# A change to a kernel

A Trainium2 kernel in raw Bass. Each change is traced through the code before it is run; then its result is given, and at the end why.

## The inputs

From the reference program:

~~~python
kernel_name = 'mk_vit_tower_d2_tok_img768_r4_58d432'
~~~

The reference program's inputs, by name, type and shape:

~~~text
x: float32 [64, 3, 224, 224]
L0_tok_W: float32 [192, 768]
L0_tok_b: float32 [192]
L0_attn_ln_w: float32 [192]
L0_attn_w_comp: float32 [192, 128]
L0_attn_w_qkv: float32 [128, 576]
L0_attn_w_reso: float32 [128, 48]
L0_attn_qn_w: float32 [16]
L0_attn_kn_w: float32 [16]
L0_attn_w_outgate: float32 [128, 192]
L0_attn_head_decay: float32 [12]
L0_attn_temperature: float32 [1]
L0_attn_w_proj: float32 [192, 192]
L0_attn_memn_w: float32 [192]
L0_attn_ffn_ln_w: float32 [192]
L0_attn_w1: float32 [192, 512]
L0_attn_w2: float32 [192, 512]
L0_attn_w3: float32 [512, 192]
L0_ffn_ln1_g: float32 [192]
L0_ffn_ln1_b: float32 [192]
L0_ffn_W1: float32 [768, 192]
L0_ffn_b1: float32 [768]
L0_ffn_ln2_g: float32 [768]
L0_ffn_ln2_b: float32 [768]
L0_ffn_W2: float32 [192, 768]
L0_ffn_b2: float32 [192]
L0_ffn_sparsity: float32 []
L1_attn_Wq: float32 [192, 192]
L1_attn_bq: float32 [192]
L1_attn_Wk: float32 [192, 192]
L1_attn_bk: float32 [192]
L1_attn_Wv: float32 [192, 192]
L1_attn_bv: float32 [192]
L1_attn_Wout: float32 [192, 192]
L1_attn_bout: float32 [192]
L1_ffn_w1: float32 [768, 192]
L1_ffn_b1: float32 [768]
L1_ffn_alpha_w1: float32 [768]
L1_ffn_alpha_a1: float32 [192]
L1_ffn_w2: float32 [192, 768]
L1_ffn_b2: float32 [192]
L1_ffn_alpha_w2: float32 [192]
L1_ffn_alpha_a2: float32 [768]
~~~

## The kernel

This version passes the check below. Parts that the changes do not touch are left out, as marked.

~~~python
from contextlib import ExitStack
import numpy as np
import concourse.bass as bass
from concourse import mybir
F32 = mybir.dt.float32
BF16 = mybir.dt.bfloat16
I32 = mybir.dt.int32
ALU = mybir.AluOpType
ACT = mybir.ActivationFunctionType
X = mybir.AxisListType.X
IMAGES, CHANNELS, SIDE, GRID = 64, 3, 224, 14
PATCH = SIDE // GRID
TOKENS = GRID * GRID
D = 192
KT = 2
KP = D // KT
# ... lines 17 to 24 left out
HJ = HID // 128
HG = H // 4
EPS_LN, EPS_RMS = 1e-5, 1e-6
ROUND = 1.5 * 2.0 ** 23
QN, QP = -8.0, 7.0
N_W = D * HID
TILES = IMAGES * TOKENS // 128
GROUP, GROUP_C, GROUP_P = 448, 4, 112
GROUPS = IMAGES * TOKENS // GROUP
def reuse(eng, done, n, bufs=2):
    if isinstance(n, int) and n <= bufs:
        return
    eng.wait_ge(done, n - bufs)
def landed(n, buf, dmas=1):
    return (n + (1 - buf)) * (8 * dmas)
class Steps:
    def __init__(self, sem):
        self.sem, self.count = sem, 0
    def begin(self, eng):
        eng.sem_clear(self.sem)
        self.count = 0
# ... lines 46 to 50 left out
    def link(self, eng, ins):
        self.mark(ins)
        self.wait(eng)
def pipeline(eng, items, stages, body):
    first = stages + 1
    end = items - (items - first) % 2
    def peeled(step):
        body(*[(step - k + 1, (step - k) % 2) if 0 <= step - k < items else None for k in range(stages)])
    for step in range(first):
        peeled(step)
    with eng.Fori(first, end - 1, 2) as it:
        for u in range(2):
            body(*[(eng.snap(it + (u - k + 1)), (first + u - k) % 2) for k in range(stages)])
    for step in range(end, items + stages - 1):
        peeled(step)
# ... lines 66 to 93 left out
        def sb(name, shape, dt=F32):
            return ctx.enter_context(nc.sbuf_tensor(name, shape, dt))
# ... lines 96 to 107 left out
def phase_a(nc, t, dst, bank, sem, stored, quant):
    with ExitStack() as ctx:
        def sb(name, shape, dt=F32):
            return ctx.enter_context(nc.sbuf_tensor("a_" + name, shape, dt))
        def s(name):
            return sem("a_" + name)
        C = 2
        ident = sb("ident", [128, 128])
# ... lines 116 to 140 left out
        stats = sb("stats", [CH, C, 6])
        mv = sb("mv", [CH, 2, C, 2])
# ... lines 143 to 194 left out
        xt_p = bank[1][:KP, 0:KT * TOKENS].rearrange("p (k n) -> p k n", k=KT)
# ... lines 196 to 206 left out
        xt_done = s("xn_transposed")
        xt_copied = s("xn_t_ready")
# ... lines 209 to 214 left out
        scaled = s("qk_scales")
# ... lines 216 to 249 left out
        down_done = s("down_done")
# ... lines 251 to 259 left out
        loads = [
            (ident[:], t["ident"]), (w_tok[:], t["w_tok"]), (b_tok[:], t["tok_b"].partition_broadcast(CH)),
# ... lines 262 to 277 left out
        def _(sp):
            with nc.allow_non_contiguous_dma(reason="small vectors by row"):
                for to, of in loads:
                    sp.dma_start(to, of).then_inc(constants, 16)
            def body(s0, s1, s2, s3, s4):
                if s0:
                    n, p = s0
                    reuse(sp, tok_done, n)
                    sp.dma_start(pixels[:, p], t["pixels"][n - 1]).then_inc(pixels_in[p], 16)
                if s4:
                    n, p = s4
                    sp.wait_ge(hn_ready, n)
                    sp.dma_start(dst[n - 1].rearrange("(c p) d -> p c d", c=C), h_new[:, p]).then_inc(stored[p], 16)
            pipeline(sp, IMAGES, 5, body)
            for p in range(2):
                sp.wait_ge(stored[p], 8 * IMAGES)
        @block.tensor
        def _(pe):
            def transpose4(to, of):
                for c in range(C):
                    for k in range(KT):
                        last = pe.transpose(to[:, k, c * CH:(c + 1) * CH], of[:, c, k * KP:(k + 1) * KP],
                                            ident[:CH, :CH])
# ... lines 301 to 327 left out
            def body(s0, s1, s2, s3):
# ... lines 329 to 341 left out
                if s1:
                    n, p = s1
                    pe.wait_ge(xt_copied, n)
# ... lines 345 to 390 left out
                if s2:
                    n, p = s2
                    pe.wait_ge(o_ready, n)
                    transpose4(xt_p, o).then_inc(ot_done, 1)
# ... lines 395 to 412 left out
                if s0:
                    n, p = s0
                    pe.wait_ge(xn_ready, n * 2)
                    transpose4(xt_p, xn).then_inc(xt_done, 1)
                if s1:
# ... lines 418 to 420 left out
                    for c in range(C):
                        pe.wait_ge(qkf_ready, (n - 1) * 2 + c + 1)
                        for part, to in enumerate((qt_p[c], kt_p[c])):
                            for g in range(HG):
                                last = pe.transpose(to[:, g * CH:(g + 1) * CH],
                                                    qk_f[:, p, c, part * H + 4 * g:part * H + 4 * g + 4, :]
                                                    .rearrange("p a b -> p (a b)"), ident[:CH, :CH])
                            last.then_inc(qkt_done, 1)
                if s3:
# ... lines 430 to 440 left out
                    last.then_inc(down_done, 1)
                if s2:
                    n, p = s2
                    pe.wait_ge(xf_ready, n)
                    if s0:
                        pe.wait_ge(xt_copied, s0[0])
                    transpose4(xt_p, xf).then_inc(xft_done, 1)
            pe.wait_ge(prepped, 2)
            pipeline(pe, IMAGES, 4, body)
        @block.scalar
        def _(act):
# ... lines 452 to 467 left out
            def body(s0, s1, s2, s3):
# ... lines 469 to 491 left out
                if s2:
                    act.wait_ge(ot_done, s2[0])
                    nc.scalar.copy(o_t[:], xt_p).then_inc(ot_copied, 1)
# ... lines 495 to 509 left out
                if s0:
                    n, p = s0
                    act.wait_ge(xt_done, n)
                    nc.scalar.copy(xn_t[:], xt_p).then_inc(xt_copied, 1)
# ... lines 514 to 530 left out
                if s2:
                    act.wait_ge(xft_done, s2[0])
                    nc.scalar.copy(xf_t[:], xt_p).then_inc(xft_copied, 1)
            pipeline(act, IMAGES, 4, body)
        @block.gpsimd
        def _(pool):
            ts, tt = nc.gpsimd.tensor_scalar, nc.gpsimd.tensor_tensor
            def body(s0, s1, s2, s3):
                link = lambda ins: steps_p.link(pool, ins)
                steps_p.begin(pool)
                if s1:
                    n, p = s1
                    for c in range(C):
                        last = ts(x0[:, p, c, :], h[:, p, c, :], mv[:, p, c, 0:1], r_ln[:, p, c:c + 1],
                                  ALU.subtract, ALU.mult)
                    link(last)
                    tt(h_x0[:, p], h[:, p], x0[:, p], ALU.add).then_inc(hx0_ready, 1)
                if s0:
                    n, p = s0
                    pool.wait_ge(mv_ready, n)
                    var, r, rr = mv[:, p, :, 1], r_ln[:, p], r_rms[:, p]
# ... lines 552 to 559 left out
                G = [gate[:, i, :] for i in range(10)]
                if s1:
                    n, p = s1
                    pool.wait_ge(act_read, n * 2)
                    link(tt(G[1], f[:, :, 1], f[:, :, 3], ALU.subtract))
                    link(ts(G[0], f[:, :, 0], 0.5, 0.5, ALU.mult, ALU.add))
                    link(ts(G[2], f[:, :, 2], 0.5, 0.5, ALU.mult, ALU.add))
                    link(tt(G[0], G[0], G[2], ALU.mult))
                    link(tt(G[1], G[1], G[1], ALU.mult))
                    link(ts(G[1], G[1], float((np.pi / 4) ** 2), 0.0, ALU.mult, ALU.add))
                    link(tt(G[2], G[1], G[1], ALU.mult))
                    for q in range(4):
                        link(ts(G[3 + q], G[1], COS[2 * q + 1], COS[2 * q], ALU.mult, ALU.add))
# ... lines 573 to 586 left out
                if s1:
                    cos_part(s1[0], 1)
                    for q in (2, 1, 0):
                        link(tt(G[6], G[6], G[2], ALU.mult))
                        link(tt(G[6], G[6], G[3 + q], ALU.add))
# ... lines 592 to 598 left out
                if s1:
                    n, p = s1
                    link(tt(G[6], G[6], G[6], ALU.mult))
                    link(ts(G[6], G[6], 2.0, -1.0, ALU.mult, ALU.add))
                    tt(G[7], G[6], G[0], ALU.mult).then_inc(amp_ready, 1)
                    pool.wait_ge(base_tanhed, n)
                    link(tt(G[8], G[8], eps[:CH, 3, :], ALU.mult))
                    link(ts(G[8], G[8], 0.5, 0.95, ALU.add, ALU.min))
                    link(ts(G[8], G[8], 0.05, 1.0, ALU.max, ALU.mult))
                    link(tt(G[9], G[8], key_w[:].rearrange("p c h -> p (c h)"), ALU.mult))
                    reuse(pool, pv_done, n)
                    for c in range(C):
                        last = tt(v_f[:, p, c, :, 0:DH], v_raw[:, c],
                                  G[9][:, c * H:(c + 1) * H].unsqueeze(2).broadcast_to([CH, H, DH]), ALU.mult)
# ... lines 613 to 624 left out
            pipeline(pool, IMAGES, 4, body)
        @block.vector
        def _(dve):
# ... lines 628 to 668 left out
            prep(tt(rank[:, 1:2], rank[:, 1:2], rank[:, 2:3], ALU.subtract))
            prep(tt(rank[:, 2:3], rank[:, 0:1], rank[:, 1:2], ALU.subtract))
# ... lines 671 to 686 left out
            def norm_x(n, p, c):
                dve.wait_ge(ln_scaled, n)
                ts(xn[:, c, :], h[:, p, c, :], mv[:, p, c, 0:1], r_both[:, p, c:c + 1],
                   ALU.subtract, ALU.mult).then_inc(xn_ready, 1)
            def body(s0, s1, s2, s3):
                link = lambda ins: steps_v.link(dve, ins)
                steps_v.begin(dve)
# ... lines 694 to 709 left out
                if s0:
                    n, p = s0
                    dve.wait_ge(h_ready, n)
                    for c in range(C):
                        last = nc.vector.bn_stats(stats[:, c, :], h[:, p, c, :])
                    link(last)
                    for c in range(C):
                        last = nc.vector.bn_aggr(mv[:, p, c, :], stats[:, c, :])
# ... lines 718 to 730 left out
                if s1:
# ... lines 732 to 734 left out
                    r, half = qk_r[:, 0, :], qk_r[:, 1, :]
# ... lines 736 to 746 left out
                if s1:
                    steps_v.wait(dve)
                    for step in range(3):
                        link(tt(half, ms, r, ALU.mult))
                        steps_v.mark(stt(half, half, -0.5, r, ALU.mult, ALU.mult))
# ... lines 752 to 756 left out
                        link(stt(r, half, 1.5, r, ALU.add, ALU.mult))
# ... lines 758 to 806 left out
                if s3:
# ... lines 808 to 814 left out
                    dve.wait_ge(down_done, n)
# ... lines 816 to 819 left out
            pipeline(dve, IMAGES, 4, body)
def phase_b(nc, t, src, dst, bank, sem, arrived, stored, quant):
    with ExitStack() as ctx:
        def sb(name, shape, dt=F32):
            return ctx.enter_context(nc.sbuf_tensor("b_" + name, shape, dt))
# ... lines 825 to 827 left out
        ident = sb("ident", [128, 128])
# ... lines 829 to 845 left out
        h_in = sb("h_in", [128, 2, D])
        stats = sb("stats", [128, 6])
        mv = sb("mv", [128, 2, 2])
# ... lines 849 to 874 left out
        front_v = Steps(s("ln1_steps_on_vector"))
        middle_v = Steps(s("ln2_steps_on_vector"))
        mv_ready = s("ln1_stats")
        r_ready = s("ln1_scale")
# ... lines 879 to 891 left out
        down_done = s("down_done")
# ... lines 893 to 897 left out
        loads = [
            (ident[:], t["ident"]), (w1[:], t["f_w1"]), (w2[:], t["f_w2"]),
# ... lines 900 to 908 left out
        def _(sp):
            with nc.allow_non_contiguous_dma(reason="small vectors by row"):
                for to, of in loads:
                    sp.dma_start(to, of).then_inc(constants, 16)
            for p in range(2):
                sp.wait_ge(arrived[p], 8 * IMAGES)
            def body(s0, s1, s2, s3):
                if s0:
                    n, p = s0
                    reuse(sp, y_ready, n)
                    reuse(sp, hb_ready, n)
                    sp.dma_start(h_in[:, p], src_t[n - 1]).then_inc(h_loaded[p], 16)
                if s3:
                    n, p = s3
                    sp.wait_ge(hn_ready, n)
                    sp.dma_start(dst_t[n - 1], h_new[:, p]).then_inc(stored[p], 16)
            pipeline(sp, TILES, 4, body)
            for p in range(2):
                sp.wait_ge(stored[p], 8 * TILES)
        @block.tensor
        def _(pe):
# ... lines 930 to 932 left out
            for half in range(2):
                for k in range(KT):
                    pe.matmul(up_p[half], beta1[:, k, :], w1[:, k, half * HALF:(half + 1) * HALF],
# ... lines 936 to 940 left out
            def up(n, p, half):
                if not (isinstance(n, int) and n == 1):
                    pe.wait_ge(z_ready, (n - 1) * 2)
                for k in range(KT):
                    last = pe.matmul(up_p[half], y_t[:, p, k, :], w1[:, k, half * HALF:(half + 1) * HALF],
                                     start=(k == 0), stop=(k == KT - 1))
                last.then_inc(up_done, 1)
            def body(s0, s1, s2):
                if s1:
                    pe.wait_ge(yt_copied, s1[0])
                    up(*s1, 0)
                if s2:
                    n, p = s2
                    pe.wait_ge(gn_ready, n)
                    for half in range(2):
                        for j in range(3):
                            at = (half * 3 + j) * 128
                            last = pe.transpose(gt_p[half][:, j * 128:(j + 1) * 128], gn[:, p, at:at + 128], ident[:])
                        last.then_inc(gt_done, 1)
                if s1:
                    up(*s1, 1)
                if s2:
                    n, p = s2
                    pe.wait_ge(gta_copied, n)
                    pe.wait_ge(gtb_copied, n)
                    reuse(pe, hn_ready, n, 1)
                    for j in range(HJ):
                        last = pe.matmul(down_p, g_t[:, j, :], w2[:, j, :], start=(j == 0), stop=(j == HJ - 1))
                    last.then_inc(down_done, 1)
                if s0:
                    n, p = s0
                    pe.wait_ge(y_ready, n)
                    reuse(pe, yt_copied, n, 1)
                    for k in range(KT):
                        last = pe.transpose(yt_p[:, k, :], y[:, p, k * KP:(k + 1) * KP], ident[:])
                    last.then_inc(yt_done, 1)
            pipeline(pe, TILES, 3, body)
        @block.scalar
        def _(act):
            def gelus(n, p, half):
                act.wait_ge(z_ready, (n - 1) * 2 + half + 1)
                hs = slice(half * HALF, (half + 1) * HALF)
                nc.scalar.activation(gelu[:, p, hs], z[:, hs], ACT.Gelu_apprx_tanh).then_inc(gelu_ready, 1)
            def body(s0, s1, s2):
                if s1:
                    n, p = s1
                    reuse(act, gn_ready, n)
                    gelus(n, p, 0)
                if s2:
                    n, p = s2
                    act.wait_ge(gt_done, (n - 1) * 2 + 1)
                    reuse(act, down_done, n, 1)
                    nc.scalar.copy(g_t[:, 0:3, :].rearrange("p j n -> p (j n)"), gt_p[0]).then_inc(gta_copied, 1)
                if s1:
                    gelus(*s1, 1)
                if s0:
                    n, p = s0
                    act.wait_ge(yt_done, n)
                    if not (isinstance(n, int) and n <= 2):
                        act.wait_ge(up_done, (n - 2) * 2)
                    nc.scalar.copy(y_t[:, p], yt_p).then_inc(yt_copied, 1)
            pipeline(act, TILES, 3, body)
        @block.gpsimd
        def _(pool):
# ... lines 1005 to 1011 left out
            def body(s0, s1, s2):
                if s0:
                    n, p = s0
                    steps_p.begin(pool)
                    pool.wait_ge(mv_ready, n)
                    link = lambda ins: steps_p.link(pool, ins)
                    var, R = mv[:, p, 1:2], [r[:, p, i:i + 1] for i in range(4)]
                    link(tt(R[0], var, eps[:], ALU.add))
                    link(tt(R[0], R[0], power[:], ALU.pow))
                    link(tt(R[1], R[0], R[0], ALU.mult))
                    link(tt(R[1], R[1], var, ALU.mult))
                    link(tt(R[1], R[1], eps[:], ALU.add))
                    link(tt(R[2], R[1], power[:], ALU.pow))
                    tt(R[3], R[2], R[0], ALU.mult).then_inc(r_ready, 1)
                if s1:
                    n, p = s1
                    reuse(pool, hn_ready, n)
                    pool.wait_ge(h_loaded[p], landed(n, p))
                    tt(h_b2[:, p], h_in[:, p], b2[:], ALU.add).then_inc(hb_ready, 1)
                    steps_p2.begin(pool)
                    pool.wait_ge(mv2_ready, n)
                    steps_p2.link(pool, tt(r2[:, p], mv2[:, p, 1:2], eps[:], ALU.add))
                    tt(r2[:, p], r2[:, p], power[:], ALU.pow).then_inc(r2_ready, 1)
            pipeline(pool, TILES, 3, body)
        @block.vector
        def _(dve):
            ts, tt, stt = nc.vector.tensor_scalar, nc.vector.tensor_tensor, nc.vector.scalar_tensor_tensor
            prep_v.begin(dve)
# ... lines 1040 to 1067 left out
            for w, low, m, P in ((w1, w1_low, 0, KP), (w2, w2_low, 1, 128)):
                prep(ts(low[:], w[:], th[:P, 4 + m:5 + m], None, ALU.is_lt))
                prep(stt(w[:].rearrange("p a b -> p (a b)"), w[:].rearrange("p a b -> p (a b)"), th[:P, 2 + m:3 + m],
                         low[:].rearrange("p a b -> p (a b)"), ALU.is_gt, ALU.subtract))
                prep(ts(w[:], w[:], scale[:P, m:m + 1], None, ALU.mult))
# ... lines 1073 to 1078 left out
            for half in range(2):
                hs = slice(half * HALF, (half + 1) * HALF)
                prep(tt(b1[:, hs], up_p[half], b1[:, hs], ALU.add))
# ... lines 1082 to 1087 left out
            def bias(n, half):
                hs = slice(half * HALF, (half + 1) * HALF)
                dve.wait_ge(up_done, (n - 1) * 2 + half + 1)
                tt(z[:, hs], up_p[half], b1[:, hs], ALU.add).then_inc(z_ready, 1)
            def body(s0, s1, s2):
                if s0:
                    n, p = s0
                    front_v.begin(dve)
                    dve.wait_ge(h_loaded[p], landed(n, p))
                    front_v.link(dve, nc.vector.bn_stats(stats[:], h_in[:, p]))
                    nc.vector.bn_aggr(mv[:, p, :], stats[:]).then_inc(mv_ready, 1)
                if s1:
                    bias(s1[0], 0)
                if s2:
                    n, p = s2
                    dve.wait_ge(gt_done, n * 2)
                    nc.vector.tensor_copy(g_t[:, 3:6, :].rearrange("p j n -> p (j n)"), gt_p[1]).then_inc(gtb_copied, 1)
                if s0:
                    n, p = s0
                    dve.wait_ge(r_ready, n)
                    ts(y[:, p], h_in[:, p], mv[:, p, 0:1], r[:, p, 3:4], ALU.subtract, ALU.mult).then_inc(y_ready, 1)
                if s1:
                    n, p = s1
                    bias(n, 1)
                    middle_v.begin(dve)
                    for half in range(2):
                        hs = slice(half * HALF, (half + 1) * HALF)
                        dve.wait_ge(gelu_ready, (n - 1) * 2 + half + 1)
                        last = nc.vector.bn_stats(stats2[:, half, :], gelu[:, p, hs])
                    middle_v.link(dve, last)
                    nc.vector.bn_aggr(mv2[:, p, :], stats2[:].rearrange("p a b -> p (a b)")).then_inc(mv2_ready, 1)
                if s2:
                    n, p = s2
                    dve.wait_ge(down_done, n)
                    dve.wait_ge(hb_ready, n)
                    if not (isinstance(n, int) and n <= 2):
                        dve.wait_ge(stored[p], landed(n - 2, p))
                    tt(h_new[:, p], down_p, h_b2[:, p], ALU.add).then_inc(hn_ready, 1)
                if s1:
                    n, p = s1
                    dve.wait_ge(r2_ready, n)
                    ts(gn[:, p], gelu[:, p], mv2[:, p, 0:1], r2[:, p], ALU.subtract, ALU.mult).then_inc(gn_ready, 1)
            pipeline(dve, TILES, 3, body)
def phase_c(nc, t, src, dst, bank, sem, arrived, stored):
    with ExitStack() as ctx:
        def sb(name, shape, dt=F32):
            return ctx.enter_context(nc.sbuf_tensor("c_" + name, shape, dt))
        def s(name):
            return sem("c_" + name)
        S = IMAGES
        B = 2
        PAIRS = H // 2
        ident = sb("ident", [128, 128])
# ... lines 1141 to 1149 left out
        h_in = sb("h_in", [128, 2, D])
        h_res = sb("h_res", [128, 2, D])
        stats = sb("stats", [128, 6])
        mv = sb("mv", [128, 2, 2])
# ... lines 1154 to 1179 left out
        front_v = Steps(s("ln_steps_on_vector"))
        mv_ready = s("ln_stats")
        steps_p = Steps(s("ln_steps_on_gpsimd"))
        r_ready = s("ln_scale")
# ... lines 1184 to 1206 left out
        loads = [
            (ident[:], t["ident"]), (w_q[:], t["w_q"]), (w_k[:], t["w_k"]), (w_v[:], t["w_v"]),
# ... lines 1209 to 1215 left out
        def _(sp):
            with nc.allow_non_contiguous_dma(reason="small vectors by row"):
                for to, of in loads:
                    sp.dma_start(to, of).then_inc(constants, 16)
            for p in range(2):
                sp.wait_ge(arrived[p], 8 * TILES)
            def body(s0, s1, s2, s3, s4):
                if s0:
                    n, p = s0
                    reuse(sp, y_ready, n)
                    for b in range(B):
                        sp.dma_start(h_in[64 * b:64 * b + 64, p], rows_of(src, n, b)).then_inc(h_loaded[p], 16)
                if s2:
                    n, p = s2
                    reuse(sp, hb_ready, n)
                    for b in range(B):
                        sp.dma_start(h_res[64 * b:64 * b + 64, p], rows_of(src, n, b)).then_inc(res_loaded[p], 16)
                if s4:
                    n, p = s4
                    sp.wait_ge(hn_ready, n)
                    for b in range(B):
                        sp.dma_start(rows_of(dst, n, b), h_new[64 * b:64 * b + 64, p]).then_inc(stored[p], 16)
            pipeline(sp, TILES, 5, body)
            for p in range(2):
                sp.wait_ge(stored[p], 16 * TILES)
        @block.tensor
        def _(pe):
# ... lines 1243 to 1251 left out
            def body(s0, s1, s2, s3):
                if s1:
# ... lines 1254 to 1258 left out
                    for k in range(KT):
                        last = pe.transpose(yt_p[:, k, :], y[:, k * KP:(k + 1) * KP], ident[:])
# ... lines 1261 to 1274 left out
                if s3:
                    n, p = s3
                    pe.wait_ge(p_ready, n)
                    for half in range(2):
                        for j in range(3):
                            pair = half * 3 + j
                            last = pe.transpose(pt_p[half][:, j * 128:(j + 1) * 128],
                                                probs[:, p, 2 * pair:2 * pair + 2, :].rearrange("p a b -> p (a b)"),
                                                ident[:])
# ... lines 1284 to 1308 left out
                if s3:
                    n, p = s3
                    pe.wait_ge(a_ready, n)
                    for k in range(KT):
                        last = pe.transpose(yt_p[:, k, :], a[:, k * KP:(k + 1) * KP], ident[:])
# ... lines 1314 to 1324 left out
            pipeline(pe, TILES, 4, body)
        @block.scalar
        def _(act):
            def body(s0, s1, s2, s3):
                if s1:
                    n, p = s1
                    act.wait_ge(yt_done, n)
                    reuse(act, k_done, n)
                    nc.scalar.copy(y_t[:, p], yt_p).then_inc(yt_copied, 1)
                if s3:
                    n, p = s3
                    for half in range(2):
                        act.wait_ge(pt_done, (n - 1) * 2 + half + 1)
                        nc.scalar.copy(p_t[:, 3 * half:3 * half + 3, :].rearrange("p j n -> p (j n)"), pt_p[half])\
                            .then_inc(pt_copied, 1)
                if s2:
                    n, p = s2
                    act.wait_ge(diff_ready, n)
                    if not (isinstance(n, int) and n <= 2):
                        act.wait_ge(pt_done, (n - 2) * 2)
                    nc.scalar.activation(probs[:, p], diff[:], ACT.Exp).then_inc(p_ready, 1)
                if s1:
                    n, p = s1
                    act.wait_ge(q_done, n)
                    if not (isinstance(n, int) and n <= 2):
                        act.wait_ge(s_done, (n - 2) * 4)
                    for g in range(HG):
                        last = nc.scalar.activation(q_t[:, p, g, :], q_p[:, g * 128:(g + 1) * 128], ACT.Identity,
                                                    bias=b_qk[:, 0, g:g + 1], scale=DH ** -0.5)
                    last.then_inc(q_ready, 1)
                if s3:
                    n, p = s3
                    act.wait_ge(at_done, n)
                    nc.scalar.copy(a_t[:], yt_p).then_inc(at_copied, 1)
            act.wait_ge(prepped, 1)
            pipeline(act, TILES, 4, body)
        @block.gpsimd
        def _(pool):
# ... lines 1363 to 1371 left out
            def body(s0, s1, s2, s3):
                if s0:
                    n, p = s0
                    steps_p.begin(pool)
                    pool.wait_ge(mv_ready, n)
                    steps_p.link(pool, tt(r[:, p:p + 1], mv[:, p, 1:2], eps[:], ALU.add))
                    tt(r[:, p:p + 1], r[:, p:p + 1], power[:], ALU.pow).then_inc(r_ready, 1)
                if s3:
                    n, p = s3
                    pool.wait_ge(res_loaded[p], landed(n, p, B))
                    reuse(pool, hn_ready, n, 1)
                    tt(h_b[:], h_res[:, p], b_out[:], ALU.add).then_inc(hb_ready, 1)
            pipeline(pool, TILES, 4, body)
        @block.vector
        def _(dve):
# ... lines 1387 to 1390 left out
            def body(s0, s1, s2, s3):
                if s0:
                    n, p = s0
                    front_v.begin(dve)
                    dve.wait_ge(h_loaded[p], landed(n, p, B))
                    front_v.link(dve, nc.vector.bn_stats(stats[:], h_in[:, p]))
                    nc.vector.bn_aggr(mv[:, p, :], stats[:]).then_inc(mv_ready, 1)
                if s2:
# ... lines 1399 to 1407 left out
                    for j in range(4):
                        last = tt(diff[:, 3 * j:3 * j + 3, :],
                                  bank[4 + j][:, 0:HG * S].rearrange("p (g n) -> p g n", g=HG),
                                  top[:, 3 * j:3 * j + 3].unsqueeze(2).broadcast_to([128, HG, S]), ALU.subtract)
# ... lines 1412 to 1422 left out
                if s0:
                    n, p = s0
                    dve.wait_ge(r_ready, n)
                    reuse(dve, yt_done, n, 1)
                    ts(y[:], h_in[:, p], mv[:, p, 0:1], r[:, p:p + 1], ALU.subtract, ALU.mult).then_inc(y_ready, 1)
# ... lines 1428 to 1448 left out
                    tt(h_new[:, p], out_p, h_b[:], ALU.add).then_inc(hn_ready, 1)
            pipeline(dve, TILES, 4, body)
def phase_d(nc, t, src, dst, bank, sem, arrived, stored):
    with ExitStack() as ctx:
        def sb(name, shape, dt=F32):
            return ctx.enter_context(nc.sbuf_tensor("d_" + name, shape, dt))
        def s(name):
            return sem("d_" + name)
        C, P = GROUP_C, GROUP_P
        ident = sb("ident", [128, 128], BF16)
        ident_f = sb("ident_f", [128, 128])
        w1 = sb("w1", [KP, KT, HID])
        w2 = sb("w2", [128, HJ, D])
        alpha_w1 = sb("alpha_w1", [KP, HID])
        alpha_w2 = sb("alpha_w2", [128, D])
        alpha_a1 = sb("alpha_a1", [128, D])
        alpha_a2 = sb("alpha_a2", [128, HID])
        inv_w1 = sb("inv_w1", [KP, HID])
        inv_w2 = sb("inv_w2", [128, D])
        q1 = sb("q1", [KP, KT, HID], BF16)
        q2 = sb("q2", [128, HJ, D], BF16)
        cols = sb("cols", [128, 2, HJ])
        b2 = sb("b2", [128, D])
        means = sb("means", [128, 4])
        levels = sb("levels", [128, 3])
        power = sb("power", [128, C])
        eps = sb("eps", [128, C])
        inv_a1 = sb("inv_a1", [128, C])
        h_in = sb("h_in", [P, 2, C, D])
        stats = sb("stats", [P, C, 6])
        mv = sb("mv", [P, 2, C, 2])
        r = sb("r", [P, 2, C])
        y = sb("y", [P, C, D])
        xq = sb("xq", [P, C, D], BF16)
        xq_t = sb("xq_t", [KP, 2, KT, GROUP], BF16)
        g = sb("g", [128, 2, HJ, GROUP])
        hq = sb("hq", [128, 2, HJ, GROUP], BF16)
        h_b = sb("h_b", [P, 2, C, D])
        o = sb("o", [P, C, D])
        h_new = sb("h_new", [P, 2, C, D])
        xt_p = bank[0][:, :].bitcast(BF16)[:KP, 0:KT * GROUP].rearrange("p (k n) -> p k n", k=KT)
        down_p = [bank[5][:P, 0:2 * D], bank[6][:P, 0:2 * D]]
        constants = s("constants_loaded")
        prep_v = Steps(s("prepare_on_vector"))
        prepped = s("prepared")
        preset = s("preset_on_gpsimd")
        h_loaded = [s(f"h_loaded_{i}") for i in range(2)]
        front_v = Steps(s("ln_steps_on_vector"))
        mv_ready = s("ln_stats")
        steps_p = Steps(s("ln_steps_on_gpsimd"))
        r_ready = s("ln_scale")
        xq_ready = s("xq_ready")
        xt_done = s("xq_transposed")
        xt_copied = s("xq_t_ready")
        up_done = s("up_done")
        gelu_ready = s("gelu_ready")
        rounded = s("gelu_rounded")
        scaled = s("hidden_scaled")
        clipped = s("hidden_clipped")
        hq_ready = s("hq_ready")
        hb_ready = s("h_plus_b2")
        down_done = s("down_done")
        o_ready = s("down_scaled")
        hn_ready = s("h_new_ready")
        src_t = src.rearrange("i n d -> (i n) d").rearrange("(t p c) d -> t p c d", p=P, c=C)
        dst_t = dst.rearrange("i n d -> (i n) d").rearrange("(t p c) d -> t p c d", p=P, c=C)
        loads = [
            (ident_f[:], t["ident"]), (w1[:], t["l1_w1"]), (w2[:], t["l1_w2"]),
            (alpha_w1[:], t["alpha_w1"].partition_broadcast(KP)),
            (alpha_w2[:], t["alpha_w2"].partition_broadcast(128)),
            (alpha_a1[:], t["alpha_a1"].partition_broadcast(128)),
            (alpha_a2[:], t["alpha_a2"].partition_broadcast(128)),
            (cols[:, 0, :], t["alpha_w1"].rearrange("(j p) -> p j", p=128)),
            (cols[:, 1, :], t["l1_b1"].rearrange("(j p) -> p j", p=128)),
            (b2[:], t["l1_b2"].partition_broadcast(128)),
        ]
        block = ctx.enter_context(nc.Block())
        @block.sync
        def _(sp):
            with nc.allow_non_contiguous_dma(reason="small vectors by row"):
                for to, of in loads:
# ... lines 1530 to 1554 stand in the diff
                            pe.wait_ge(gelu_ready, (n - 1) * HJ + j - 3)
                        elif not (isinstance(n, int) and n == 1):
                            pe.wait_ge(gelu_ready, (n - 1) * HJ + min(j - 1, 0) if j < 2 else (n - 1) * HJ)
                        for k in range(KT):
# ... lines 1559 to 1566 stand in the diff
                        for j in range(HJ):
                            last = pe.matmul(down_p[c // 2][:, (c % 2) * D:(c % 2 + 1) * D],
# ... lines 1569 to 1589 stand in the diff
                        act.wait_ge(up_done, (n - 1) * HJ + j + 1)
                        nc.scalar.activation(g[:, p, j, :], bank[1 + j % 4][:, 0:GROUP], ACT.Gelu,
                                             bias=cols[:, 1, j:j + 1], scale=cols[:, 0, j:j + 1]).then_inc(gelu_ready, 1)
                        if j % 3 == 2:
                            G = g[:, p, j - 2:j + 1, :]
# ... lines 1595 to 1630 stand in the diff
            prep_v.begin(dve)
            def prep(ins):
                prep_v.link(dve, ins)
            dve.wait_ge(constants, 16 * len(loads))
            dve.wait_ge(preset, 1)
            prep(nc.vector.tensor_reduce(means[:, 0:1], alpha_a1[:], X, ALU.add))
            prep(nc.vector.tensor_reduce(means[:, 1:2], alpha_a2[:], X, ALU.add))
            prep(ts(means[:, 0:1], means[:, 0:1], 1.0 / D, None, ALU.mult))
            prep(ts(means[:, 1:2], means[:, 1:2], 1.0 / HID, None, ALU.mult))
            prep(nc.vector.reciprocal(means[:, 2:4], means[:, 0:2]))
            prep(ts(levels[:, 1:2], means[:, 3:4], -1.0, None, ALU.mult))
            prep(tt(levels[:, 0:1], means[:, 3:4], levels[:, 1:2], ALU.max))
            prep(ts(levels[:, 1:2], levels[:, 0:1], -10.0, QN, ALU.mult, ALU.max))
            prep(ts(levels[:, 0:1], levels[:, 0:1], 10.0, QP, ALU.mult, ALU.min))
            prep(ts(levels[:, 0:2], levels[:, 0:2], ROUND, None, ALU.add))
            prep(nc.vector.memset(levels[:, 2:3], ROUND))
            prep(ts(inv_a1[:], eps[:], 0.0, means[:, 2:3], ALU.mult, ALU.add))
            prep(nc.vector.reciprocal(inv_w1[:], alpha_w1[:]))
            prep(nc.vector.reciprocal(inv_w2[:], alpha_w2[:]))
            prep(tt(w1[:], w1[:], inv_w1[:].unsqueeze(1).broadcast_to([KP, KT, HID]), ALU.mult))
            prep(tt(w2[:], w2[:], inv_w2[:].unsqueeze(1).broadcast_to([128, HJ, D]), ALU.mult))
            for w, q in ((w1, q1), (w2, q2)):
                prep(ts(w[:], w[:], QN, QP, ALU.max, ALU.min))
                prep(ts(q[:], w[:], ROUND, -ROUND, ALU.add, ALU.add))
# ... lines 1655 to 1664 stand in the diff
                    front_v.link(dve, last)
# ... lines 1666 to 1701 stand in the diff
    freq = (1.0 / 10000.0 ** (np.arange(0, DH, 2, dtype=f) / DH)).astype(f)
    angle = np.outer(pos, freq).astype(f)
    cos = np.concatenate([np.cos(angle)] * 2, -1)
    sin = np.concatenate([-np.sin(angle), np.sin(angle)], -1)
    rope = np.stack([cos, sin], 1).reshape(2, CH, 2, DH).transpose(1, 0, 2, 3)
    key, query = np.meshgrid(np.arange(CH), np.arange(CH), indexing="ij")
    diag = np.repeat(np.eye(4), DH * 2, 0)[:, :, None].repeat(DH + 1, 2)
    return {
        "ident": np.eye(128, dtype=f), "rope": np.ascontiguousarray(rope, f),
        "causal": (key <= query).astype(f), "diag": diag.astype(f),
        "position": (pos + 1).reshape(2, CH).T.astype(f).copy(),
    }
def rows(w, p):
    w = np.asarray(w)
    return np.ascontiguousarray(w.reshape(-1, p, w.shape[1]).transpose(1, 0, 2))
def padded_heads(w):
    w = w.reshape(HG, 4, DH, -1)
    w = np.concatenate([w, np.zeros_like(w)], 2).reshape(HG, 128, -1)
    if w.shape[2] == 1:
        return w.transpose(2, 1, 0)
    return w.transpose(2, 0, 1).reshape(KT, KP, HG, 128).transpose(1, 0, 2, 3)
def kernel(**inputs):
    import concourse.bacc as bacc
    from concourse.bass_utils import run_bass_kernel_spmd
    a = {k: np.asarray(v) for k, v in inputs.items()}
    x = a["x"].reshape(IMAGES, CHANNELS, GRID, PATCH, GRID, PATCH)
    pixels = x.transpose(0, 1, 3, 5, 2, 4).reshape(IMAGES, PIX_T, 128, TOKENS).transpose(0, 2, 1, 3)
# ... lines 1729 to 1767 left out
~~~

## The check

Each version is built for the chip and then run in the instruction-level simulator with its race detector on. The run must end, and the outputs must be finite and agree with the reference within bounds. A version can fail by a data race, a semaphore race, a deadlock, NaN or inf, wrong values, a read of memory that it has not written, or a refusal by the build. The simulator fills memory that was never written with NaN and refuses most reads of bytes that still belong to an earlier tile.

## Change 1, to the kernel above

~~~diff
--- before.py
+++ after.py
@@ -1530,25 +1530,25 @@
                     sp.dma_start(to, of).then_inc(constants, 16)
             for p in range(2):
                 sp.wait_ge(arrived[p], 16 * TILES)
-            def body(s0, s1, s2, s3):
+            def body(s0, s1, s2, s3, s4):
                 if s0:
                     n, p = s0
                     reuse(sp, xq_ready, n)
                     reuse(sp, hb_ready, n)
                     sp.dma_start(h_in[:, p], src_t[n - 1]).then_inc(h_loaded[p], 16)
-                if s3:
-                    n, p = s3
+                if s4:
+                    n, p = s4
                     sp.wait_ge(hn_ready, n)
                     sp.dma_start(dst_t[n - 1], h_new[:, p]).then_inc(stored[p], 16)
-            pipeline(sp, GROUPS, 4, body)
+            pipeline(sp, GROUPS, 5, body)
             for p in range(2):
                 sp.wait_ge(stored[p], 8 * GROUPS)
         @block.tensor
         def _(pe):
             pe.wait_ge(prepped, 1)
-            def body(s0, s1, s2):
-                if s1:
-                    n, p = s1
+            def body(s0, s1, s2, s3):
+                if s2:
+                    n, p = s2
                     pe.wait_ge(xt_copied, n)
                     for j in range(HJ):
                         if j >= 4:
@@ -1559,8 +1559,16 @@
                             last = pe.matmul(bank[1 + j % 4][:, 0:GROUP], q1[:, k, j * 128:(j + 1) * 128],
                                              xq_t[:, p, k, :], start=(k == 0), stop=(k == KT - 1))
                         last.then_inc(up_done, 1)
-                if s2:
-                    n, p = s2
+                if s1:
+                    n, p = s1
+                    pe.wait_ge(xq_ready, n)
+                    reuse(pe, xt_copied, n, 1)
+                    for c in range(C):
+                        for k in range(KT):
+                            last = pe.transpose(xt_p[:, k, c * P:(c + 1) * P], xq[:, c, k * KP:(k + 1) * KP], ident[:P, :P])
+                    last.then_inc(xt_done, 1)
+                if s3:
+                    n, p = s3
                     pe.wait_ge(hq_ready, n)
                     reuse(pe, o_ready, n, 1)
                     for c in range(C):
@@ -1569,21 +1577,13 @@
                                              hq[:, p, j, c * P:(c + 1) * P], q2[:, j, :],
                                              start=(j == 0), stop=(j == HJ - 1))
                     last.then_inc(down_done, 1)
-                if s0:
-                    n, p = s0
-                    pe.wait_ge(xq_ready, n)
-                    reuse(pe, xt_copied, n, 1)
-                    for c in range(C):
-                        for k in range(KT):
-                            last = pe.transpose(xt_p[:, k, c * P:(c + 1) * P], xq[:, c, k * KP:(k + 1) * KP], ident[:P, :P])
-                    last.then_inc(xt_done, 1)
-            pipeline(pe, GROUPS, 3, body)
+            pipeline(pe, GROUPS, 4, body)
         @block.scalar
         def _(act):
             act.wait_ge(prepped, 1)
-            def body(s0, s1, s2):
-                if s1:
-                    n, p = s1
+            def body(s0, s1, s2, s3):
+                if s2:
+                    n, p = s2
                     if not (isinstance(n, int) and n <= 2):
                         act.wait_ge(hq_ready, n - 2)
                     for j in range(HJ):
@@ -1595,36 +1595,41 @@
                             act.wait_ge(gelu_ready, (n - 1) * HJ + j + 1)
                             nc.scalar.activation(G, G, ACT.Identity, bias=levels[:, 2:3], scale=means[:, 3:4])\
                                 .then_inc(scaled, 1)
-                if s0:
-                    n, p = s0
+                if s1:
+                    n, p = s1
                     act.wait_ge(xt_done, n)
                     if not (isinstance(n, int) and n <= 2):
                         act.wait_ge(up_done, (n - 2) * HJ)
                     nc.scalar.copy(xq_t[:, p], xt_p).then_inc(xt_copied, 1)
-            pipeline(act, GROUPS, 3, body)
+            pipeline(act, GROUPS, 4, body)
         @block.gpsimd
         def _(pool):
             ts, tt = nc.gpsimd.tensor_scalar, nc.gpsimd.tensor_tensor
             nc.gpsimd.memset(power[:], -0.5)
             nc.gpsimd.memset(eps[:], EPS_LN).then_inc(preset, 1)
             pool.wait_ge(prepped, 1)
-            def body(s0, s1, s2):
-                if s0:
-                    n, p = s0
+            def body(s0, s1, s2, s3):
+                if s0:
                     steps_p.begin(pool)
+                if s3:
+                    n, p = s3
+                    pool.wait_ge(clipped, n * 2)
+                    reuse(pool, down_done, n)
+                if s0:
+                    n, p = s0
                     pool.wait_ge(mv_ready, n)
                     steps_p.link(pool, tt(r[:, p], mv[:, p, :, 1], eps[:P], ALU.add))
                     steps_p.link(pool, tt(r[:, p], r[:, p], power[:P], ALU.pow))
                     tt(r[:, p], r[:, p], inv_a1[:P], ALU.mult).then_inc(r_ready, 1)
+                if s3:
+                    n, p = s3
+                    ts(hq[:, p], g[:, p], 1.0, -ROUND, ALU.mult, ALU.add).then_inc(hq_ready, 1)
                 if s1:
                     n, p = s1
                     pool.wait_ge(h_loaded[p], landed(n, p))
                     reuse(pool, hn_ready, n)
-                    pool.wait_ge(clipped, n * 2)
-                    reuse(pool, down_done, n)
                     tt(h_b[:, p], h_in[:, p], b2[:P].unsqueeze(1).broadcast_to([P, C, D]), ALU.add).then_inc(hb_ready, 1)
-                    ts(hq[:, p], g[:, p], 1.0, -ROUND, ALU.mult, ALU.add).then_inc(hq_ready, 1)
-            pipeline(pool, GROUPS, 3, body)
+            pipeline(pool, GROUPS, 4, body)
         @block.vector
         def _(dve):
             ts, tt = nc.vector.tensor_scalar, nc.vector.tensor_tensor
@@ -1655,10 +1660,14 @@
             prep(ts(cols[:, 0, :], cols[:, 0, :], means[:, 0:1], None, ALU.mult))
             prep(ts(alpha_w2[:], alpha_w2[:], means[:, 1:2], None, ALU.mult))
             nc.vector.tensor_copy(ident[:], ident_f[:]).then_inc(prepped, 1)
-            def body(s0, s1, s2):
-                if s0:
-                    n, p = s0
-                    front_v.begin(dve)
+            def clip(n, p, half):
+                G = g[:, p, 3 * half:3 * half + 3, :]
+                dve.wait_ge(scaled, (n - 1) * 2 + half + 1)
+                ts(G, G, levels[:, 0:1], levels[:, 1:2], ALU.min, ALU.max).then_inc(clipped, 1)
+            def body(s0, s1, s2, s3):
+                front_v.begin(dve)
+                if s0:
+                    n, p = s0
                     dve.wait_ge(h_loaded[p], landed(n, p))
                     for c in range(C):
                         last = nc.vector.bn_stats(stats[:, c, :], h_in[:, p, c, :])
@@ -1666,36 +1675,32 @@
                     for c in range(C):
                         last = nc.vector.bn_aggr(mv[:, p, c, :], stats[:, c, :])
                     last.then_inc(mv_ready, 1)
-                if s2:
-                    n, p = s2
+                if s1:
+                    n, p = s1
+                    dve.wait_ge(r_ready, n)
+                    for c in range(C):
+                        last = ts(y[:, c, :], h_in[:, p, c, :], mv[:, p, c, 0:1], r[:, p, c:c + 1], ALU.subtract, ALU.mult)
+                    front_v.link(dve, last)
+                    front_v.link(dve, ts(y[:], y[:], ROUND, ROUND + QP, ALU.add, ALU.min))
+                    reuse(dve, xt_done, n, 1)
+                    ts(xq[:], y[:], ROUND + QN, -ROUND, ALU.max, ALU.add).then_inc(xq_ready, 1)
+                if s2:
+                    clip(*s2, 0)
+                if s3:
+                    n, p = s3
                     dve.wait_ge(down_done, n)
                     for half in range(2):
                         last = tt(o[:, 2 * half:2 * half + 2, :], down_p[half].rearrange("p (c d) -> p c d", c=2),
                                   alpha_w2[:P].unsqueeze(1).broadcast_to([P, 2, D]), ALU.mult)
                     last.then_inc(o_ready, 1)
-                if s0:
-                    n, p = s0
-                    dve.wait_ge(r_ready, n)
-                    for c in range(C):
-                        last = ts(y[:, c, :], h_in[:, p, c, :], mv[:, p, c, 0:1], r[:, p, c:c + 1], ALU.subtract, ALU.mult)
-                    front_v.link(dve, last)
-                    front_v.link(dve, ts(y[:], y[:], ROUND, ROUND + QP, ALU.add, ALU.min))
-                    reuse(dve, xt_done, n, 1)
-                    ts(xq[:], y[:], ROUND + QN, -ROUND, ALU.max, ALU.add).then_inc(xq_ready, 1)
-                if s2:
-                    n, p = s2
                     dve.wait_ge(o_ready, n)
                     dve.wait_ge(hb_ready, n)
                     if not (isinstance(n, int) and n <= 2):
                         dve.wait_ge(stored[p], landed(n - 2, p))
                     tt(h_new[:, p], o[:], h_b[:, p], ALU.add).then_inc(hn_ready, 1)
-                if s1:
-                    n, p = s1
-                    for half in range(2):
-                        G = g[:, p, 3 * half:3 * half + 3, :]
-                        dve.wait_ge(scaled, (n - 1) * 2 + half + 1)
-                        ts(G, G, levels[:, 0:1], levels[:, 1:2], ALU.min, ALU.max).then_inc(clipped, 1)
-            pipeline(dve, GROUPS, 3, body)
+                if s2:
+                    clip(*s2, 1)
+            pipeline(dve, GROUPS, 4, body)
 def shape_constants():
     f = np.float32
     pos = np.arange(TOKENS, dtype=f)
~~~

### Trace

1. The hunks in order.
 - SP: five stages; the store moves from s3 to s4. Touches `h_in`, `h_new`, `h_loaded`, `stored`.
 - PE: four stages; up at s2, transposes at s1, down at s3, in that order. Touches banks 0, 1–4, 5, 6.
 - ACT: GELU at s2, the `xq_t` copy at s1.
 - Pool: the `clipped` and `down_done` waits go to the top under s3, `r` stays at s0, `hq` moves to s3, `h_b` stays at s1.
 - DVE: `front_v.begin` becomes unconditional, `y`/`xq` move to s1, a new helper `clip` runs at s2 in two places, `o`/`h_new` move to s3.

2. Trip counts. GROUPS = 64·196/448 = 28.
 - Four stages: `first` = 5, `end` = 28 − (23 % 2) = 27. The loop runs `it` = 5, 7, …, 25, so steps 5 to 26; steps 0–4 and 27–30 are peeled. Item 28 enters s0 at step 27 and leaves s3 at step 30.
 - SP: `first` = 6, `end` = 28. The loop covers steps 6–27; peeled steps 28–31 finish s4.
 - At loop entry s3 on the compute engines has n = 5−3+1 = 3, and s4 on SP has n = 3, so `n - 2` = 1 is a real count. The final wait is 8·28 = 224, which is 14 stores of 16 per parity. The counts agree.

3. Does the new order deadlock? Number a step k by its s0 item, so s1 = k−1, s2 = k−2, s3 = k−3, s4 = k−4.
 - SP `load(k)` needs `xq_ready` k−2 (DVE step k−1) and `hb_ready` k−2 (Pool step k−1).
 - Pool step k−1 puts `hq(k−4)` before `h_b(k−2)`. The `h_b` waits `hn_ready` k−4, which DVE makes in its step k−1 from `down_done` k−4, which PE makes from `hq_ready` k−4. That `hq` is already issued, so the chain goes forward.
 - Pool's top waits in step k are `clipped` 2(k−3), from DVE at the end of step k−1, and `down_done` k−5, from PE step k−2. Then comes `mv_ready` k, issued first in DVE step k.
 - DVE step k: `r_ready` k−1 is from Pool step k−1. `xt_done` k−2 is from PE step k−1. `clip(k−2, 0)` needs ACT's GELU in step k, which needs PE's up in step k, which needs `xt_copied` k−2 from ACT step k−1. Then `down_done` k−3 follows PE's transposes of `xq(k−1)`, which DVE made earlier in the same step.
 - ACT GELU of k−2 waits `hq_ready` k−4, from Pool step k−1.
 - DVE `h_new(k−3)` waits the store of k−5, in SP step k−1. That SP step first loads k−1, needing items k−3 of `xq` and `h_b`, both made in step k−2.
 No cycle is found.

4. The first steps. At step 0 DVE makes stats 1 and Pool makes `r(1)`; at step 1 DVE makes `xq(1)`, PE transposes it and ACT copies it; at step 2 up(1) and GELU run; at step 3 Pool, with `clipped` ≥ 2, makes `hq(1)`, and down(1) and `h_new(1)` follow. SP `load(3)` at step 2 wants `xq_ready` ≥ 1 and `hb_ready` ≥ 1, both from step 1. `load(5)` wants `hb_ready` ≥ 3; `h_b(3)` at Pool step 3 wants `hn_ready` ≥ 1, from DVE step 3. It runs.

5. `r` now lives one step longer: may Pool overwrite `r[:, p]` before `y(n−2)` has read it? Pool writes `r(n)` after `mv_ready` n. DVE issues that `bn_aggr` in step n−1 (zero-based), one step after `y(n−2)`, and `front_v.link(dve, last)` waited there for the last `y` instruction. VectorE is a strict FIFO per the Trainium skill's PSUM page, and the link gives completion. Two buffers suffice.

6. `mv` is also held longer. `bn_aggr(n)` overwrites item n−2's half. Its readers are Pool's first `r(n−2)` instruction, closed by DVE's `r_ready` n−2 wait in the preceding step, and DVE's own `y(n−2)`, closed by the same link. The read of `mv` in `y(n−1)` sits behind `r_ready` n−1, which itself follows `mv_ready` n−1, so the write is visible.

7. `h_in` is read by `bn_stats`, `y` and `h_b`. The reload waits `xq_ready` n−2, downstream of `y`, and `hb_ready` n−2. `landed(3, 0)` = 32 cannot be met by another load's increments, since load 5 waits for both readers of item 3. `h_loaded` therefore is unambiguous for the Pool wait at s1 too.

8. `y` and `xq` are single. `xq(n)` waits `xt_done` n−1. For `y(n)` against the read in the earlier `ts(xq[:], y[:], …)` of n−1: in DVE's step the `h_loaded` n+1 wait implies `xq_ready` n−1, and in the tail `down_done` follows PE's transpose of that item. It is ordered by semaphores.

9. `front_v` counts. `begin` clears at the start of each body; links give 1 in s0, then 2 and 3 in s1. Each link waits at once, so nothing is outstanding at a clear. With s0 absent the counts are 1 and 2; with both absent the clear is idle. The unconditional `begin` is needed for s1 in the tail, and it is there.

10. `g`, `hq`, `xq_t`. GELU(n) waits `hq_ready` n−2, so Pool has read the half. `clip` 0 touches j 0–2 after `scaled` 2n−1 while ACT writes j 3–5; `clip` 1 waits 2n. `hq(n)` waits `clipped` 2n, counting both clips, and `down_done` n−2. The Pool waits stand ahead of the `r` chain, but the `hq` instruction follows on the same engine. `xq_t` copy n waits `up_done` 6(n−2).

11. PSUM. Bank 0: transposes wait `xt_copied` n−1, ACT waits `xt_done`. Banks 1–4: at j = 0 the wait is 6(n−1)−1, the GELU of j = 4 of the previous item; at j = 1 it is 6(n−1); at j = 4, 6(n−1)+1. Each matches the last reader of that bank. Banks 5 and 6: `reuse(pe, o_ready, n, 1)` against DVE's read, whose increment sits on the second instruction. The Trainium skill's PSUM page makes same-bank overlap of two engines an error; none remains.

12. `o`, `h_b`, `h_new`. `o` is read after `o_ready` n. `h_b(n)` waits `hn_ready` n−2; `h_new(n)` waits `stored` for n−2; the store waits `hn_ready` n. Operands and engines are those of the old instructions, GpSimd still touches only SBUF, and no buffer grows.

13. Weighing: the change delays each consumer a stage, and every two-slot buffer still has a wait at distance two. The riskiest new access is Pool's overwrite of `r[:, p]` now that `y` reads it a step later; it is closed by `pool.wait_ge(mv_ready, n)` together with `front_v.link(dve, last)`. The expectation is a pass.

Verdict before the run: it passes the check (chance of passing: 90 in 100).

### Result

The version failed with a data race.

~~~text
RaceCondition: Single-core race (core 0)
WRITE(d_stats) without proper synchronization with prior op READ(d_stats) which is DVE instruction #7154, but this WRITE is only synchronized with DVE instructions through #7153.
Prior Instruction I-7197 : DVE BNStatsAggregate wait:S[d_ln_steps_on_vector]>=1 out=[dt.float32@d_mv_set:[[16, 112], [1, 2]]] in=[dt.float32@d_stats_set:[[24, 112], [1, 6]]] 
Current Instruction I-7203 : DVE BNStats wait:S[d_h_loaded_1]>=16 out=[dt.float32@d_stats_set:[[24, 112], [1, 6]]] in=[dt.float32@d_h_in_set+768:[[1536, 112], [1, 192]]] 
~~~

## Trying a fix

I-7197, DVE #7154, is a `bn_aggr` of item 1 reading the single buffer `stats`. I-7203, the first `bn_stats` of item 2 (`h_loaded_1` >= 16), overwrites it, synchronized only through #7153, the last `bn_stats`, which `front_v.link` waited for. The `bn_aggr` calls increment only `mv_ready`. The old body waited `r_ready` of the same item, downstream of `mv_ready`. The change moved that wait to s1, so step 0 has none before step 1 writes `stats`. From step 1 on, the linked `y` instruction follows `bn_aggr` and happens to cover it. With `stats` kept as a single buffer, the repair must supply completion of item n-1's `bn_aggr` before `bn_stats` of n. `reuse(dve, mv_ready, n, 1)` states this for every n and leaves `front_v` counts alone. Phases b and c keep the same-item `r_ready` wait.

~~~diff
--- before.py
+++ after.py
@@ -1670,4 +1670,5 @@
                     n, p = s0
                     dve.wait_ge(h_loaded[p], landed(n, p))
+                    reuse(dve, mv_ready, n, 1)
                     for c in range(C):
                         last = nc.vector.bn_stats(stats[:, c, :], h_in[:, p, c, :])
~~~

`mv_ready` rises once per item, on the last `bn_aggr`, so n-1 means that all four reads of `stats` have ended. The increment was issued earlier on the same engine, so no deadlock can come from it, and no clear touches that count. No memory is added. What remains is a second fault hidden behind this early one; recounting `y`, `o`, `mv` and `r` through the tail finds each ordered, `o` by way of `clipped`, `hq_ready` and `down_done`. Chance of passing: 91 in 100.

The patched version passed the check.

The run confirms that the missing order lay between `bn_aggr` of one item and `bn_stats` of the next, and that no second fault showed behind it; the patched version was not run on a chip. The patch cures the fault with a real completion wait and keeps every part of the change. It adds order only at step 1, since the `y` links already give it later.

## Why change 1 failed

The deciding rule is the one the message applies: on VectorE, a write after a read of the same bytes needs a completion wait or an explicit drain, and issue order alone is not enough. Before the change, the `r_ready` wait of the same trip supplied it.

On the chip harm is unclear: VectorE is strict FIFO in the Trainium skill's PSUM page, and the same-engine hazard that its VectorE page reports as measured is read-after-write, which does not settle this write-after-read.

The trace in hindsight. No step asked what orders two uses of the buffer `stats`; step 4 only says that the statistics are made. Step 6 examined `mv` and its aggregates and left out their other operand; step 1's list for DVE omits it as well. Step 13's claim that "every two-slot buffer still has a wait at distance two" passes over this one-slot buffer, written on every trip that has s0. Its clause that the change delays each consumer a stage is also wrong: `r` stays at s0, `h_b` stays at s1, and `hq` moves two stages, from s1 to s3.

The diff shows the loss: the block that starts with `dve.wait_ge(r_ready, n)` goes from s0 to s1. Running step 4's first trip for DVE alone, with s1 `None`, would have shown no wait but the one on `h_loaded` between the two accesses. The patched version puts a wait on `mv_ready` there.

Step 5's `front_v.link(dve, last)` protects `r` from item 3 on, and the same link protects `stats` there; it does not exist at the first step. Step 9's clause that the unconditional `begin` is needed for s1 in the tail claims too much: with `begin` under s0, the tail's two links would only count on from 3 to 4 and 5. The counts in steps 2, 4, 7 and 11 hold on recount.

To carry over. When a block is moved to a later pipeline stage, list every buffer its waits used to protect, single-slot scratch included, and run the first peeled trips, where the later stage is absent, for an overwrite with no completion wait, also one on the same engine.
